# Start credits on the semaphores that release buffers, with every wait on them raised by the same amount

A Trainium2 kernel in raw Bass, reviewed for correctness before it was run.

## The reference

~~~python
import numpy as np
import jax
import jax.numpy as jnp
def _softmax(x, axis=-1):
    return jax.nn.softmax(x, axis=axis)
def _gelu(x):
    return jax.nn.gelu(x, approximate=True)
def _silu(x):
    return jax.nn.silu(x)
def _sigmoid(x):
    return jax.nn.sigmoid(x)
def _layernorm(x, axis=-1, eps=1e-05):
    m = jnp.mean(x, axis=axis, keepdims=True)
    v = jnp.var(x, axis=axis, keepdims=True)
    return (x - m) / jnp.sqrt(v + eps)
def _scatter_add(tgt, idx, src, axis=0):
    return tgt.at[idx].add(src)
def _segment_sum(src, seg, n):
    return jax.ops.segment_sum(src, seg, n)
kernel_name = 'mk_adj_preln_d1_adj_r2_a637f5'
def setup_inputs(seed: int=0):
    np.random.seed(seed)
    _w = jnp.asarray
    def _rec_inputs():
        import jax
        import jax.numpy as jnp
        _gk = jax.random.key(seed)
        x = -0.0005207 + 1.001 * jax.random.normal(jax.random.fold_in(_gk, 1), (4096, 256), jnp.float32)
        _a = jax.random.bernoulli(jax.random.fold_in(_gk, 2), 0.00390625, (4096, 4096))
        _af = _a.astype(jnp.float32)
        adj = _af
        return (x, adj)
    x, adj = _rec_inputs()
    def _L0_gnn_setup():
        import jax, jax.numpy as jnp
        import numpy as np
        N = 2048
        INPUT_DIM = 256
        KEY_DIM = 64
        OUT_DIM = 256
        N_HEADS = 8
        IDENTITY_BIAS = 0.01
        MASK_VAL = 1e+16
        def _xavier(key, shape, gain=np.sqrt(2.0)):
            std = gain * np.sqrt(2.0 / (shape[-2] + shape[-1]))
            return jax.random.normal(key, shape, dtype=jnp.float32) * np.float32(std)
        key = jax.random.key(seed)
        kx, ka, kk, kq, kv, ko = jax.random.split(key, 6)
        node_matrix = jax.random.normal(kx, (N, INPUT_DIM), dtype=jnp.float32)
        adjacency_matrix = jax.random.bernoulli(ka, 0.01, (N, N)).astype(jnp.float32)
        Wks = _xavier(kk, (N_HEADS, INPUT_DIM, KEY_DIM))
        Wqs = _xavier(kq, (N_HEADS, INPUT_DIM, KEY_DIM))
        Wvs = _xavier(kv, (N_HEADS, INPUT_DIM, KEY_DIM))
        Wo = _xavier(ko, (N_HEADS, KEY_DIM, OUT_DIM))
        return {'node_matrix': node_matrix, 'adjacency_matrix': adjacency_matrix, 'Wks': Wks, 'Wqs': Wqs, 'Wvs': Wvs, 'Wo': Wo}
    _L0_gnn_all = _L0_gnn_setup()
    _L0_gnn_in = {k: v for k, v in _L0_gnn_all.items() if k in ('Wks', 'Wqs', 'Wvs', 'Wo')}
    del _L0_gnn_all
    return {'x': x, 'adj': adj, 'L0_gnn_Wks': _L0_gnn_in['Wks'], 'L0_gnn_Wqs': _L0_gnn_in['Wqs'], 'L0_gnn_Wvs': _L0_gnn_in['Wvs'], 'L0_gnn_Wo': _L0_gnn_in['Wo']}
def reference(x, adj, L0_gnn_Wks, L0_gnn_Wqs, L0_gnn_Wvs, L0_gnn_Wo):
    import jax
    import jax.numpy as jnp
    def _L0_gnn_ref(node_matrix, adjacency_matrix, Wks, Wqs, Wvs, Wo):
        import jax, jax.numpy as jnp
        import numpy as np
        N = 2048
        INPUT_DIM = 256
        KEY_DIM = 64
        OUT_DIM = 256
        N_HEADS = 8
        IDENTITY_BIAS = 0.01
        MASK_VAL = 1e+16
        def _xavier(key, shape, gain=np.sqrt(2.0)):
            std = gain * np.sqrt(2.0 / (shape[-2] + shape[-1]))
            return jax.random.normal(key, shape, dtype=jnp.float32) * np.float32(std)
        n = node_matrix.shape[0]
        kd = Wks.shape[-1]
        eye = jnp.eye(n, dtype=node_matrix.dtype)
        adj = jnp.maximum(adjacency_matrix, eye)
        q = jnp.einsum('nd,hdk->hnk', node_matrix, Wqs)
        k = jnp.einsum('nd,hdk->hnk', node_matrix, Wks)
        v = jnp.einsum('nd,hdk->hnk', node_matrix, Wvs)
        scores = jnp.einsum('hqk,hmk->hqm', q, k) * kd ** (-0.5)
        scores = scores + IDENTITY_BIAS * eye - MASK_VAL * (1.0 - adj)
        att = jax.nn.softmax(scores, axis=-1)
        return jnp.einsum('hqm,hmk,hko->qo', att, v, Wo)
    h = jnp.maximum(_layernorm(x, axis=-1), 0.0)
    x = x + _L0_gnn_ref(h, adj, L0_gnn_Wks, L0_gnn_Wqs, L0_gnn_Wvs, L0_gnn_Wo)
    return x
_drawn_inputs = setup_inputs
def setup_inputs(seed=0):
    import zlib
    import numpy as np
    out = dict(_drawn_inputs(seed))
    spreads = {}
    factors = {}
    for name, (base, spread) in spreads.items():
        noise = np.random.default_rng([zlib.crc32(name.encode()), seed]).standard_normal(out[name].shape)
        drawn = base * np.exp(spread * noise) if base else spread * noise
        out[name] = jnp.asarray(drawn.astype(out[name].dtype))
    for name, factor in factors.items():
        out[name] = (out[name] * factor).astype(out[name].dtype)
    return out
~~~

## The kernel before

This version passed the check below.

~~~python
from contextlib import ExitStack
import concourse.bass as bass
from concourse import mybir
from concourse.alu_op_type import AluOpType as ALU
ACT = mybir.ActivationFunctionType
AX_X = mybir.AxisListType.X
F32 = mybir.dt.float32
F32R = mybir.dt.float32r
BF16 = mybir.dt.bfloat16
N, D, HEADS, KD = 4096, 256, 8, 64
P = 128
DC = D // P
GROUP = 4
GROUPS = HEADS // GROUP
QT = 2
QW = QT * P
PAIRS = N // QW
STEPS = PAIRS * GROUP
MT = N // P
SLOT = 1024
SPT = N // SLOT
SLOTS = QT * SPT
TS = MT // 2
RING = 4
BANK = 512
CH = 512
EPS = 1e-5
SCALE = float(KD) ** -0.5
IDENTITY_BIAS = 0.01
MASK_VAL = 1e16
LOWEST = -3.0e38
PLAN = [1, 2, 3, 4, 5, 6, 7, None]
QUERY_AT = 3
def count(i, h, per, extra):
    return i * (GROUP * per) + (h * per + extra)
def wait_apart(engine, sem, value, passed):
    engine.wait_ge(sem, value)
    engine.sem_inc(passed, 1)
def blk_norm(nc, sem, x, hT, xb, stats, mv, rstd, half, hb, psT, ident):
    NB = N // CH
    R = CH // P
    x_v = x.rearrange("(n r p) d -> n p r d", p=P, r=R)
    x_in = [sem(f"x_in{b}") for b in range(2)]
    h_out = [sem(f"h_out{b}") for b in range(2)]
    consts, stat1, aggr, var_ready, rstd_ready = (sem(s) for s in ("n_consts", "n_stat1", "n_aggr", "n_var", "n_rstd"))
    normed, x_transposed, h_ready, passed = sem("normed"), sem("x_transposed"), sem("h_ready"), sem("n_passed")
    with nc.Block() as block:
        @block.sync
        def _(sp):
            def load(n, b):
                sp.dma_start(xb[b], x_v[bass.ds(n, 1), :, :, :].rearrange("a p r d -> p (a r) d")).then_inc(x_in[b], 16)
            load(0, 0)
            load(1, 1)
            with sp.Fori(0, NB // 2 - 1) as i:
                for b in range(2):
                    sp.wait_ge(x_transposed, i * 2 + b + 1)
                    load(i * 2 + (b + 2), b)
        @block.gpsimd
        def _(pool):
            with pool.Fori(0, NB // 2) as i:
                for b in range(2):
                    pool.wait_ge(var_ready, i * 2 + (b + 1))
                    nc.gpsimd.tensor_tensor(rstd[:, b, :], mv[:, b, :, 1], half[:, :], ALU.pow).then_inc(rstd_ready, 1)
        @block.vector
        def _(dve):
            nc.vector.memset(half[:, :], -0.5).then_inc(consts, 1)
            dve.wait_ge(consts, 1)
            with dve.Fori(0, NB // 2) as i:
                for b in range(2):
                    dve.wait_ge(x_in[b], i * 16 + 16)
                    for r in range(R):
                        nc.vector.bn_stats(stats[:, b, r, :], xb[b][:, r, :]).then_inc(stat1, 1)
                    for r in range(R):
                        wait_apart(dve, stat1, i * (2 * R) + (b * R + r + 1), passed)
                        nc.vector.bn_aggr(mv[:, b, r, :], stats[:, b, r, :]).then_inc(aggr, 1)
                    dve.wait_ge(aggr, i * (2 * R) + (b * R + R))
                    nc.vector.tensor_scalar(mv[:, b, :, 1], mv[:, b, :, 1], EPS, None, ALU.add).then_inc(var_ready, 1)
                    dve.wait_ge(rstd_ready, i * 2 + (b + 1))
                    for r in range(R):
                        last = nc.vector.tensor_scalar(xb[b][:, r, :], xb[b][:, r, :], mv[:, b, r, 0:1],
                                                       rstd[:, b, r:r + 1], ALU.subtract, ALU.mult)
                    last.then_inc(normed, 1)
        @block.tensor
        def _(pe):
            with pe.Fori(0, NB // 2) as i:
                for b in range(2):
                    pe.wait_ge(normed, i * 2 + (b + 1))
                    pe.wait_ge(h_ready, i * 2 + b)
                    for c in range(DC):
                        for r in range(R):
                            last = nc.tensor.transpose(psT[c][:, r * P:(r + 1) * P], xb[b][:, r, c * P:(c + 1) * P],
                                                       ident[:, :])
                    last.then_inc(x_transposed, 1)
        @block.scalar
        def _(act):
            def one(i, b):
                act.wait_ge(x_transposed, i * 2 + (b + 1))
                for c in range(DC):
                    last = nc.scalar.activation(hb[b][:, c, :], psT[c][:, :], ACT.Relu)
                last.then_inc(h_ready, 1)
                act.wait_ge(h_ready, i * 2 + (b + 1))
                act.dma_start(hT[:, :, bass.ds((i * 2 + b) * CH, CH)], hb[b]).then_inc(h_out[b], 16)
            one(0, 0)
            one(0, 1)
            with act.Fori(1, NB // 2) as i:
                for b in range(2):
                    act.wait_ge(h_out[b], i * 16)
                    one(i, b)
            for b in range(2):
                act.wait_ge(h_out[b], 16 * (NB // 2))
def blk_keys_values(nc, sem, g, hT, Wq, Wk, Wv, Wo, K2, V, hc, wk, wv, wq, wo, psK, psV):
    NC = N // CH
    heads = slice(g * GROUP, (g + 1) * GROUP)
    w_in = sem(f"w_in{g}")
    h_in = [sem(f"h_in{g}{b}") for b in range(2)]
    k_proj, v_proj, k_hi, k_lo, v_act, v_dve = (sem(f"{s}{g}") for s in ("k_proj", "v_proj", "k_hi", "k_lo", "v_act", "v_dve"))
    with nc.Block() as block:
        @block.sync
        def _(sp):
            def load(n, b):
                sp.dma_start(hc[b], hT[:, :, bass.ds(n * CH, CH)]).then_inc(h_in[b], 16)
            load(0, 0)
            load(1, 1)
            with sp.Fori(0, NC // 2 - 1) as i:
                for b in range(2):
                    sp.wait_ge(v_proj, i * 4 + (2 * b + 2))
                    load(i * 2 + (b + 2), b)
        @block.scalar
        def _(act):
            for w, dst in ((Wk, wk), (Wq, wq)):
                for c in range(DC):
                    for copy in range(2):
                        act.dma_start(dst[:, c, :, copy * KD:(copy + 1) * KD],
                                      w[heads, c * P:(c + 1) * P, :].rearrange("h p k -> p h k")).then_inc(w_in, 16)
            for c in range(DC):
                act.dma_start(wv[:, c, :].rearrange("p (h k) -> p h k", k=KD),
                              Wv[heads, c * P:(c + 1) * P, :].rearrange("h p k -> p h k")).then_inc(w_in, 16)
            for copy in range(2):
                act.dma_start(wo[copy * KD:(copy + 1) * KD, :, :], Wo[heads, :, :].rearrange("h k d -> k h d")).then_inc(w_in, 16)
            with act.Fori(0, NC // 2) as i:
                for b in range(2):
                    for h in range(GROUP):
                        act.wait_ge(k_proj, i * (2 * GROUP) + (b * GROUP + h + 1))
                        nc.scalar.activation(K2[:, h, bass.ds((i * 2 + b) * CH, CH)], psK[h], ACT.Copy).then_inc(k_hi, 1)
                    act.wait_ge(v_proj, i * 4 + (2 * b + 1))
                    nc.scalar.activation(V[:, bass.ds((i * 2 + b) * 4, 2), :], psV[0][:, :].rearrange("p (a n) -> p a n", a=2),
                                         ACT.Copy).then_inc(v_act, 1)
        @block.vector
        def _(dve):
            with dve.Fori(0, NC // 2) as i:
                for b in range(2):
                    for h in range(GROUP):
                        dve.wait_ge(k_hi, i * (2 * GROUP) + (b * GROUP + h + 1))
                        lo = K2[KD:2 * KD, h, bass.ds((i * 2 + b) * CH, CH)]
                        hi = K2.bitcast(F32)[KD:2 * KD, h, bass.ds((i * 2 + b) * CH, CH)]
                        nc.vector.tensor_tensor(lo, psK[h][KD:2 * KD, :], hi, ALU.subtract).then_inc(k_lo, 1)
                    dve.wait_ge(v_proj, i * 4 + (2 * b + 2))
                    nc.vector.tensor_copy(V[:, bass.ds((i * 2 + b) * 4 + 2, 2), :],
                                          psV[1][:, :].rearrange("p (a n) -> p a n", a=2)).then_inc(v_dve, 1)
        @block.tensor
        def _(pe):
            pe.wait_ge(w_in, 16 * (4 * DC + DC + 2))
            with pe.Fori(0, NC // 2) as i:
                for b in range(2):
                    pe.wait_ge(h_in[b], i * 16 + 16)
                    pe.wait_ge(k_lo, i * (2 * GROUP) + b * GROUP)
                    for h in range(GROUP):
                        for c in range(DC):
                            last = nc.tensor.matmul(psK[h], wk[:, c, h, :], hc[b][:, c, :], start=(c == 0), stop=(c == DC - 1))
                        last.then_inc(k_proj, 1)
                    for u, read in ((0, v_act), (1, v_dve)):
                        pe.wait_ge(read, i * 2 + b)
                        for a in range(2):
                            m = 2 * u + a
                            for c in range(DC):
                                last = nc.tensor.matmul(psV[u][:, a * 256:(a + 1) * 256], hc[b][:, c, m * P:(m + 1) * P],
                                                        wv[:, c, :], start=(c == 0), stop=(c == DC - 1))
                        last.then_inc(v_proj, 1)
def blk_attention(nc, sem, g, hT, adj, base, result, K2, V, wq, wo, S, B, notI, diag, QH, QL, hq, PT, O, acc, res,
                  mx, negm, sums, den, rden, psS, psT, psO, psP, ident):
    hq_in, base_in, stored = sem(f"hq_in{g}"), sem(f"base_in{g}"), sem(f"stored{g}")
    dve_passed, pool_passed = sem(f"dve_passed{g}"), sem(f"pool_passed{g}")
    adj_in = [sem(f"adj_in{g}{k}") for k in range(SPT)]
    (bias_conv, bias_ready, q_proj, q_hi, q_lo, scores_ready, slot_masked, max_reduced, row_ready, probs_ready,
     transposed, pt_act, pt_dve, pt_free, o_ready, projected, summed, den_ready, head_added) = (
        sem(f"{s}{g}") for s in (
            "bias_conv", "bias_ready", "q_proj", "q_hi", "q_lo", "scores_ready", "slot_masked", "max_reduced", "row_ready",
            "probs_ready", "transposed", "pt_act", "pt_dve", "pt_free", "o_ready", "projected", "summed", "den_ready",
            "head_added"))
    def steps(engine, body):
        with engine.Fori(0, PAIRS - 1) as i:
            for h in range(GROUP):
                body(i, h, True, True)
        for h in range(GROUP):
            body(PAIRS - 1, h, h + 1 < GROUP, h + 2 < GROUP)
    with nc.Block() as block:
        @block.sync
        def _(sp):
            def load_hq(i):
                sp.dma_start(hq[:, :, :], hT[:, :, bass.ds(i * QW, QW)]).then_inc(hq_in, 16)
            def load_base(i):
                sp.dma_start(acc[:, :, :], base[bass.ds(i * QW, QW), :].rearrange("(a p) d -> p a d", p=P)).then_inc(base_in, 16)
            def store(i):
                sp.wait_ge(head_added, count(i, 3, 1, 1))
                sp.dma_start(result[bass.ds(i * QW, QW), :].rearrange("(a p) d -> p a d", p=P), res[:, :, :]).then_inc(stored, 16)
            load_hq(0)
            load_base(0)
            with sp.Fori(0, PAIRS - 1) as i:
                sp.wait_ge(q_proj, count(i, 4, 1, 0))
                load_hq(i + 1)
                store(i)
                load_base(i + 1)
            store(PAIRS - 1)
            sp.wait_ge(stored, 16 * PAIRS)
        @block.gpsimd
        def _(pool):
            def fill(i, first):
                for q in range(QT):
                    for k in range(SPT):
                        if not first:
                            pool.wait_ge(slot_masked, count(i, 0, SLOTS, 0) - (SLOTS - (q * SPT + k + 1)))
                        rows = adj[bass.ds(i * QW + q * P, P), k * SLOT:(k + 1) * SLOT]
                        pool.dma_start(B[:, q, k * SLOT:(k + 1) * SLOT], rows).then_inc(adj_in[k], 16)
                    for k in range(SPT):
                        wait_apart(pool, adj_in[k], i * (16 * QT) + 16 * (q + 1), pool_passed)
                        part = B[:, q, k * SLOT:(k + 1) * SLOT]
                        last = nc.gpsimd.tensor_scalar(part, part, -1.0, MASK_VAL / SCALE, ALU.add, ALU.mult)
                    last.then_inc(bias_conv, 1)
                    pool.wait_ge(bias_conv, i * QT + q + 1)
                    own = B[:, q, bass.ds(i * QW + q * P, P)]
                    nc.gpsimd.tensor_tensor(own, own, notI[:, :], ALU.mult).then_inc(bias_ready, 1)
            fill(0, True)
            with pool.Fori(1, PAIRS) as i:
                fill(i, False)
        @block.tensor
        def _(pe):
            def query(i, h, wait_hq, first):
                if wait_hq:
                    pe.wait_ge(hq_in, i * 16 + 16)
                pe.wait_ge(q_lo, count(i, h, 1, 0))
                if not first:
                    pe.wait_ge(head_added, count(i, h, 1, -2))
                for c in range(DC):
                    last = nc.tensor.matmul(psP[:, 0:QW], wq[:, c, h, :], hq[:, c, :], start=(c == 0), stop=(c == DC - 1))
                last.then_inc(q_proj, 1)
            def scores(i, h, j, first=False):
                q, k = divmod(j, SPT)
                if j == 0:
                    pe.wait_ge(q_hi, count(i, h, 1, 1))
                    pe.wait_ge(q_lo, count(i, h, 1, 1))
                if not (first and j < 2):
                    pe.wait_ge(slot_masked, count(i, h, SLOTS, j - 1))
                for part, hi in ((QH, True), (QL, False)):
                    for b in range(SLOT // BANK):
                        col = k * SLOT + b * BANK
                        last = nc.tensor.matmul(psS[j % 2][:, b * BANK:(b + 1) * BANK], part[:, h % 2, q * P:(q + 1) * P],
                                                K2[:, h, col:col + BANK], start=hi, stop=not hi)
                last.then_inc(scores_ready, 1)
            def transposes(i, h, s):
                if s % 4 == 0:
                    pe.wait_ge(probs_ready, count(i, h, SLOTS, SPT + s // 4 + 1))
                pe.wait_ge(pt_dve if s % 2 else pt_act, count(i, h, TS // 2, s // 2))
                for a in range(2):
                    for q in range(QT):
                        col = (2 * s + a) * P
                        last = nc.tensor.transpose(psT[s % 2][:, a * QW + q * P:a * QW + (q + 1) * P],
                                                   S[:, h % 2, q, col:col + P], ident[:, :])
                last.then_inc(transposed, 1)
            def values(i, h, s):
                pe.wait_ge(pt_dve if s % 2 else pt_act, count(i, h, TS // 2, s // 2 + 1))
                if s == 0:
                    pe.wait_ge(o_ready, count(i, h, 1, 0))
                for a in range(2):
                    last = nc.tensor.matmul(psO[a * KD:(a + 1) * KD, 0:QW], V[:, 2 * s + a, h * KD:(h + 1) * KD],
                                            PT[:, s % RING, a * QW:(a + 1) * QW], start=(s == 0), stop=(s == TS - 1))
                last.then_inc(pt_free, 1)
            def project(i, h, nxt2):
                pe.wait_ge(o_ready, count(i, h, 1, 1))
                pe.wait_ge(head_added, count(i, h, 1, 0))
                if nxt2:
                    pe.wait_ge(q_lo, count(i, h, 1, 3))
                for q in range(QT):
                    last = nc.tensor.matmul(psP[:, q * D:(q + 1) * D], O[:, q * P:(q + 1) * P], wo[:, h, :], start=True, stop=True)
                last.then_inc(projected, 1)
            def step(i, h, nxt, nxt2):
                i1, h1 = (i, h + 1) if h + 1 < GROUP else (i + 1, 0)
                i2, h2 = (i, h + 2) if h + 2 < GROUP else (i + 1, h + 2 - GROUP)
                for c, j in enumerate(PLAN):
                    if nxt and j is not None:
                        scores(i1, h1, j)
                    transposes(i, h, 2 * c)
                    transposes(i, h, 2 * c + 1)
                    if c:
                        values(i, h, 2 * c - 2)
                        values(i, h, 2 * c - 1)
                    if nxt2 and c == QUERY_AT:
                        query(i2, h2, h2 == 0, False)
                values(i, h, TS - 2)
                values(i, h, TS - 1)
                if nxt2:
                    scores(i2, h2, 0)
                project(i, h, nxt2)
            pe.sem_inc(pt_free, RING)
            query(0, 0, True, True)
            query(0, 1, False, True)
            for j in range(SLOTS):
                scores(0, 0, j, True)
            scores(0, 1, 0)
            steps(pe, step)
        @block.scalar
        def _(act):
            def query_hi(i, h):
                act.wait_ge(q_proj, count(i, h, 1, 1))
                nc.scalar.activation(QH[:, h % 2, :], psP[:, 0:QW], ACT.Copy).then_inc(q_hi, 1)
            def exps(i, h, q, k):
                if k == 0:
                    act.wait_ge(row_ready, count(i, h, QT, q + 1))
                part = S[:, h % 2, q, k * SLOT:(k + 1) * SLOT]
                nc.scalar.activation(part, part, ACT.Exp, bias=negm[:, h % 2, q:q + 1],
                                     accum_out=sums[:, h % 2, q, k:k + 1]).then_inc(probs_ready, 1)
            def step(i, h, nxt, nxt2):
                i1, h1 = (i, h + 1) if h + 1 < GROUP else (i + 1, 0)
                i2, h2 = (i, h + 2) if h + 2 < GROUP else (i + 1, h + 2 - GROUP)
                for c in range(TS // 2):
                    s = 2 * c
                    act.wait_ge(transposed, count(i, h, TS, s + 1))
                    act.wait_ge(pt_free, count(i, h, TS, s + 1))
                    nc.scalar.activation(PT[:, s % RING, :], psT[0][:, :], ACT.Copy).then_inc(pt_act, 1)
                    if c % 2 == 0 and c < 6:
                        exps(i, h, 1, c // 2 + 1)
                    if nxt and c >= SPT:
                        exps(i1, h1, 0, c - SPT)
                    if nxt2 and c == QUERY_AT:
                        act.wait_ge(scores_ready, count(i, h, SLOTS, SLOTS))
                        query_hi(i2, h2)
                if nxt:
                    exps(i1, h1, 1, 0)
                act.wait_ge(pt_free, count(i, h, TS, TS + RING))
                act.wait_ge(projected, count(i, h, 1, 0))
                nc.scalar.activation(O[:, :], psO[:, 0:QW], ACT.Copy).then_inc(o_ready, 1)
            query_hi(0, 0)
            query_hi(0, 1)
            for k in range(SPT):
                exps(0, 0, 0, k)
            exps(0, 0, 1, 0)
            steps(act, step)
        @block.vector
        def _(dve):
            def query_lo(i, h):
                dve.wait_ge(q_hi, count(i, h, 1, 1))
                nc.vector.tensor_tensor(QL[:, h % 2, :], psP[:, 0:QW], QH.bitcast(F32)[:, h % 2, :],
                                        ALU.subtract).then_inc(q_lo, 1)
            def mask(i, h, j):
                q, k = divmod(j, SPT)
                if h == 0 and k == 0:
                    dve.wait_ge(bias_ready, i * QT + (q + 1))
                wait_apart(dve, scores_ready, count(i, h, SLOTS, j + 1), dve_passed)
                part = S[:, h % 2, q, k * SLOT:(k + 1) * SLOT]
                nc.vector.tensor_tensor_reduce(out=part, in0=psS[j % 2][:, :], in1=B[:, q, k * SLOT:(k + 1) * SLOT],
                                               scale=SCALE, scalar=LOWEST, op0=ALU.add, op1=ALU.max,
                                               accum_out=mx[:, h % 2, q, k:k + 1]).then_inc(slot_masked, 1)
                if k == SPT - 1:
                    dve.wait_ge(slot_masked, count(i, h, SLOTS, j + 1))
                    own = S[:, h % 2, q, bass.ds(i * QW + q * P, P)]
                    nc.vector.tensor_tensor(own, own, diag[:, :], ALU.add)
                    nc.vector.tensor_reduce(negm[:, h % 2, q:q + 1], mx[:, h % 2, q, :], AX_X, ALU.max,
                                            negate=True).then_inc(row_ready, 1)
            def denominators(i, h):
                dve.wait_ge(probs_ready, count(i, h, SLOTS, SLOTS))
                nc.vector.tensor_reduce(den[:, :], sums[:, h % 2, :, :], AX_X, ALU.add).then_inc(summed, 1)
                dve.wait_ge(summed, count(i, h, 1, 1))
                nc.vector.reciprocal(rden[:, :], den[:, :]).then_inc(den_ready, 1)
            def add_head(i, h):
                dve.wait_ge(projected, count(i, h, 1, 1))
                dve.wait_ge(den_ready, count(i, h, 1, 1))
                if h == 0:
                    dve.wait_ge(base_in, i * 16 + 16)
                else:
                    dve.wait_ge(head_added, count(i, h, 1, 0))
                if h == GROUP - 1:
                    dve.wait_ge(stored, i * 16)
                dst = res if h == GROUP - 1 else acc
                for q in range(QT):
                    last = nc.vector.scalar_tensor_tensor(out=dst[:, q, :], in0=psP[:, q * D:(q + 1) * D],
                                                          scalar=rden[:, q:q + 1], in1=acc[:, q, :],
                                                          op0=ALU.mult, op1=ALU.add)
                last.then_inc(head_added, 1)
            def step(i, h, nxt, nxt2):
                i1, h1 = (i, h + 1) if h + 1 < GROUP else (i + 1, 0)
                i2, h2 = (i, h + 2) if h + 2 < GROUP else (i + 1, h + 2 - GROUP)
                for c, j in enumerate(PLAN):
                    if nxt and j is not None:
                        mask(i1, h1, j)
                    s = 2 * c + 1
                    dve.wait_ge(transposed, count(i, h, TS, s + 1))
                    dve.wait_ge(pt_free, count(i, h, TS, s + 1))
                    nc.vector.tensor_copy(PT[:, s % RING, :], psT[1][:, :]).then_inc(pt_dve, 1)
                    if nxt2 and c == QUERY_AT:
                        query_lo(i2, h2)
                denominators(i, h)
                if nxt2:
                    mask(i2, h2, 0)
                add_head(i, h)
            query_lo(0, 0)
            query_lo(0, 1)
            for j in range(SLOTS):
                mask(0, 0, j)
            mask(0, 1, 0)
            steps(dve, step)
def build(nc, x, adj, Wk, Wq, Wv, Wo, out):
    hT = nc.dram_tensor("hT_scratch", [P, DC, N], F32, kind="Internal").ap()
    partial = nc.dram_tensor("partial_scratch", [N, D], F32, kind="Internal").ap()
    with ExitStack() as ctx:
        def sb(name, shape, dt=F32):
            return ctx.enter_context(nc.sbuf_tensor(name, shape, dt))
        def sem(name):
            return ctx.enter_context(nc.semaphore(name))
        K2 = sb("K2", [P, GROUP, N], F32R)
        V = sb("V", [P, MT, GROUP * KD])
        S = sb("S", [P, 2, QT, N])
        B = sb("B", [P, QT, N], BF16)
        PT = sb("PT", [P, RING, 2 * QW])
        QH = sb("QH", [P, 2, QW], F32R)
        QL = sb("QL", [P, 2, QW], F32R)
        hq = sb("hq", [P, DC, QW])
        wq = sb("wq", [P, DC, GROUP, 2 * KD])
        wo = sb("wo", [P, GROUP, D])
        O = sb("O", [P, QW])
        acc = sb("acc", [P, QT, D])
        res = sb("res", [P, QT, D])
        ident = sb("ident", [P, P])
        notI = sb("notI", [P, P], BF16)
        diag = sb("diag", [P, P])
        mx = sb("mx", [P, 2, QT, SPT])
        negm = sb("negm", [P, 2, QT])
        sums = sb("sums", [P, 2, QT, SPT])
        den = sb("den", [P, QT])
        rden = sb("rden", [P, QT])
        stats = sb("stats", [P, 2, CH // P, 6])
        mv = sb("mv", [P, 2, CH // P, 2])
        rstd = sb("rstd", [P, 2, CH // P])
        half = sb("half", [P, CH // P])
        psS = [ctx.enter_context(nc.psum_tensor(f"psS{j}", [P, SLOT], F32)) for j in range(2)]
        psT = [ctx.enter_context(nc.psum_tensor(f"psT{j}", [P, BANK], F32)) for j in range(2)]
        psO = ctx.enter_context(nc.psum_tensor("psO", [P, BANK], F32))
        psP = ctx.enter_context(nc.psum_tensor("psP", [P, BANK], F32))
        xb = [S[:, 0, 0, b * 1024:(b + 1) * 1024].rearrange("p (r d) -> p r d", d=D) for b in range(2)]
        hb = [S[:, 0, 1, b * 1024:(b + 1) * 1024].rearrange("p (c n) -> p c n", c=DC) for b in range(2)]
        hc = [S[:, 1, 0, b * 1024:(b + 1) * 1024].rearrange("p (c n) -> p c n", c=DC) for b in range(2)]
        wk = S[:, 1, 1, 0:1024].rearrange("p (c h k) -> p c h k", c=DC, h=GROUP)
        wv = S[:, 1, 1, 1024:1536].rearrange("p (c n) -> p c n", c=DC)
        psK = [psS[h // 2][:, (h % 2) * BANK:(h % 2 + 1) * BANK] for h in range(GROUP)]
        ones_set, consts = sem("ones_set"), sem("consts")
        with nc.Block() as block:
            @block.gpsimd
            def _(pool):
                nc.gpsimd.memset(ident[:, :], 0.0).then_inc(ones_set, 1)
                nc.gpsimd.memset(notI[:, :], 1.0).then_inc(ones_set, 1)
                nc.gpsimd.memset(diag[:, :], 0.0).then_inc(ones_set, 1)
                pool.wait_ge(ones_set, 3)
                for m, fill in ((ident, 1.0), (notI, 0.0), (diag, IDENTITY_BIAS)):
                    nc.gpsimd.affine_select(out=m[:, :], in_=m[:, :], compare_op=ALU.not_equal, fill=fill, base=0,
                                            pattern=[[-1, P]], channel_multiplier=1).then_inc(consts, 1)
                pool.wait_ge(consts, 3)
        blk_norm(nc, sem, x, hT, xb, stats, mv, rstd, half, hb, psT, ident)
        for g in range(GROUPS):
            blk_keys_values(nc, sem, g, hT, Wq, Wk, Wv, Wo, K2, V, hc, wk, wv, wq, wo, psK, psT)
            blk_attention(nc, sem, g, hT, adj, x if g == 0 else partial, out if g == GROUPS - 1 else partial,
                          K2, V, wq, wo, S, B, notI, diag, QH, QL, hq, PT, O, acc, res,
                          mx, negm, sums, den, rden, psS, psT, psO, psP, ident)
def kernel(x, adj, L0_gnn_Wks, L0_gnn_Wqs, L0_gnn_Wvs, L0_gnn_Wo):
    import concourse.bacc as bacc
    import numpy as np
    from concourse.bass_utils import run_bass_kernel_spmd
    nc = bacc.Bacc("TRN2", target_bir_lowering=False, num_devices=1)
    arrays, args = {}, []
    for name, a in (("x", x), ("adj", adj), ("Wk", L0_gnn_Wks), ("Wq", L0_gnn_Wqs), ("Wv", L0_gnn_Wvs), ("Wo", L0_gnn_Wo)):
        a = np.ascontiguousarray(a)
        arrays[f"in_{name}"] = a
        args.append(nc.dram_tensor(f"in_{name}", a.shape, mybir.dt.from_np(a.dtype), kind="ExternalInput").ap())
    out = nc.dram_tensor("out", [N, D], F32, kind="ExternalOutput").ap()
    build(nc, *args, out)
    r = run_bass_kernel_spmd(nc, [arrays], core_ids=[0])
    return r.results[0]["out"]
~~~

## The change

The kernel computes a pre-norm graph attention layer over 4096 nodes with hand-placed semaphores on five engines. The change gives several of the semaphores that hand a buffer back to its producer one credit each (`START`, or `16 * START` for the store semaphore), posted by the engine that owns its later increments. All waits on those semaphores rise by the same amount, so a first-use wait that used to compare with zero now waits for a real increment. Data flow, buffers and instruction order are meant to stay as they were.

~~~diff
--- before.py
+++ after.py
@@ -30,8 +30,9 @@
 MASK_VAL = 1e16
 LOWEST = -3.0e38
 PLAN = [1, 2, 3, 4, 5, 6, 7, None]
 QUERY_AT = 3
+START = 1
 def count(i, h, per, extra):
     return i * (GROUP * per) + (h * per + extra)
 def wait_apart(engine, sem, value, passed):
     engine.wait_ge(sem, value)
@@ -84,9 +85,9 @@
         def _(pe):
             with pe.Fori(0, NB // 2) as i:
                 for b in range(2):
                     pe.wait_ge(normed, i * 2 + (b + 1))
-                    pe.wait_ge(h_ready, i * 2 + b)
+                    pe.wait_ge(h_ready, i * 2 + (b + START))
                     for c in range(DC):
                         for r in range(R):
                             last = nc.tensor.transpose(psT[c][:, r * P:(r + 1) * P], xb[b][:, r, c * P:(c + 1) * P],
                                                        ident[:, :])
@@ -97,10 +98,11 @@
                 act.wait_ge(x_transposed, i * 2 + (b + 1))
                 for c in range(DC):
                     last = nc.scalar.activation(hb[b][:, c, :], psT[c][:, :], ACT.Relu)
                 last.then_inc(h_ready, 1)
-                act.wait_ge(h_ready, i * 2 + (b + 1))
+                act.wait_ge(h_ready, i * 2 + (b + 1 + START))
                 act.dma_start(hT[:, :, bass.ds((i * 2 + b) * CH, CH)], hb[b]).then_inc(h_out[b], 16)
+            act.sem_inc(h_ready, START)
             one(0, 0)
             one(0, 1)
             with act.Fori(1, NB // 2) as i:
                 for b in range(2):
@@ -136,8 +138,9 @@
                 act.dma_start(wv[:, c, :].rearrange("p (h k) -> p h k", k=KD),
                               Wv[heads, c * P:(c + 1) * P, :].rearrange("h p k -> p h k")).then_inc(w_in, 16)
             for copy in range(2):
                 act.dma_start(wo[copy * KD:(copy + 1) * KD, :, :], Wo[heads, :, :].rearrange("h k d -> k h d")).then_inc(w_in, 16)
+            act.sem_inc(v_act, START)
             with act.Fori(0, NC // 2) as i:
                 for b in range(2):
                     for h in range(GROUP):
                         act.wait_ge(k_proj, i * (2 * GROUP) + (b * GROUP + h + 1))
@@ -146,8 +149,10 @@
                     nc.scalar.activation(V[:, bass.ds((i * 2 + b) * 4, 2), :], psV[0][:, :].rearrange("p (a n) -> p a n", a=2),
                                          ACT.Copy).then_inc(v_act, 1)
         @block.vector
         def _(dve):
+            dve.sem_inc(k_lo, START)
+            dve.sem_inc(v_dve, START)
             with dve.Fori(0, NC // 2) as i:
                 for b in range(2):
                     for h in range(GROUP):
                         dve.wait_ge(k_hi, i * (2 * GROUP) + (b * GROUP + h + 1))
@@ -162,15 +167,15 @@
             pe.wait_ge(w_in, 16 * (4 * DC + DC + 2))
             with pe.Fori(0, NC // 2) as i:
                 for b in range(2):
                     pe.wait_ge(h_in[b], i * 16 + 16)
-                    pe.wait_ge(k_lo, i * (2 * GROUP) + b * GROUP)
+                    pe.wait_ge(k_lo, i * (2 * GROUP) + (b * GROUP + START))
                     for h in range(GROUP):
                         for c in range(DC):
                             last = nc.tensor.matmul(psK[h], wk[:, c, h, :], hc[b][:, c, :], start=(c == 0), stop=(c == DC - 1))
                         last.then_inc(k_proj, 1)
                     for u, read in ((0, v_act), (1, v_dve)):
-                        pe.wait_ge(read, i * 2 + b)
+                        pe.wait_ge(read, i * 2 + (b + START))
                         for a in range(2):
                             m = 2 * u + a
                             for c in range(DC):
                                 last = nc.tensor.matmul(psV[u][:, a * 256:(a + 1) * 256], hc[b][:, c, m * P:(m + 1) * P],
@@ -200,19 +205,20 @@
                 sp.dma_start(hq[:, :, :], hT[:, :, bass.ds(i * QW, QW)]).then_inc(hq_in, 16)
             def load_base(i):
                 sp.dma_start(acc[:, :, :], base[bass.ds(i * QW, QW), :].rearrange("(a p) d -> p a d", p=P)).then_inc(base_in, 16)
             def store(i):
-                sp.wait_ge(head_added, count(i, 3, 1, 1))
+                sp.wait_ge(head_added, count(i, 3, 1, 1 + START))
                 sp.dma_start(result[bass.ds(i * QW, QW), :].rearrange("(a p) d -> p a d", p=P), res[:, :, :]).then_inc(stored, 16)
+            sp.sem_inc(stored, 16 * START)
             load_hq(0)
             load_base(0)
             with sp.Fori(0, PAIRS - 1) as i:
                 sp.wait_ge(q_proj, count(i, 4, 1, 0))
                 load_hq(i + 1)
                 store(i)
                 load_base(i + 1)
             store(PAIRS - 1)
-            sp.wait_ge(stored, 16 * PAIRS)
+            sp.wait_ge(stored, 16 * (PAIRS + START))
         @block.gpsimd
         def _(pool):
             def fill(i, first):
                 for q in range(QT):
@@ -238,9 +244,9 @@
                 if wait_hq:
                     pe.wait_ge(hq_in, i * 16 + 16)
                 pe.wait_ge(q_lo, count(i, h, 1, 0))
                 if not first:
-                    pe.wait_ge(head_added, count(i, h, 1, -2))
+                    pe.wait_ge(head_added, count(i, h, 1, START - 2))
                 for c in range(DC):
                     last = nc.tensor.matmul(psP[:, 0:QW], wq[:, c, h, :], hq[:, c, :], start=(c == 0), stop=(c == DC - 1))
                 last.then_inc(q_proj, 1)
             def scores(i, h, j, first=False):
@@ -258,26 +264,26 @@
                 last.then_inc(scores_ready, 1)
             def transposes(i, h, s):
                 if s % 4 == 0:
                     pe.wait_ge(probs_ready, count(i, h, SLOTS, SPT + s // 4 + 1))
-                pe.wait_ge(pt_dve if s % 2 else pt_act, count(i, h, TS // 2, s // 2))
+                pe.wait_ge(pt_dve if s % 2 else pt_act, count(i, h, TS // 2, s // 2 + START))
                 for a in range(2):
                     for q in range(QT):
                         col = (2 * s + a) * P
                         last = nc.tensor.transpose(psT[s % 2][:, a * QW + q * P:a * QW + (q + 1) * P],
                                                    S[:, h % 2, q, col:col + P], ident[:, :])
                 last.then_inc(transposed, 1)
             def values(i, h, s):
-                pe.wait_ge(pt_dve if s % 2 else pt_act, count(i, h, TS // 2, s // 2 + 1))
+                pe.wait_ge(pt_dve if s % 2 else pt_act, count(i, h, TS // 2, s // 2 + 1 + START))
                 if s == 0:
-                    pe.wait_ge(o_ready, count(i, h, 1, 0))
+                    pe.wait_ge(o_ready, count(i, h, 1, START))
                 for a in range(2):
                     last = nc.tensor.matmul(psO[a * KD:(a + 1) * KD, 0:QW], V[:, 2 * s + a, h * KD:(h + 1) * KD],
                                             PT[:, s % RING, a * QW:(a + 1) * QW], start=(s == 0), stop=(s == TS - 1))
                 last.then_inc(pt_free, 1)
             def project(i, h, nxt2):
-                pe.wait_ge(o_ready, count(i, h, 1, 1))
-                pe.wait_ge(head_added, count(i, h, 1, 0))
+                pe.wait_ge(o_ready, count(i, h, 1, 1 + START))
+                pe.wait_ge(head_added, count(i, h, 1, START))
                 if nxt2:
                     pe.wait_ge(q_lo, count(i, h, 1, 3))
                 for q in range(QT):
                     last = nc.tensor.matmul(psP[:, q * D:(q + 1) * D], O[:, q * P:(q + 1) * P], wo[:, h, :], start=True, stop=True)
@@ -300,8 +306,9 @@
                 if nxt2:
                     scores(i2, h2, 0)
                 project(i, h, nxt2)
             pe.sem_inc(pt_free, RING)
+            pe.sem_inc(projected, START)
             query(0, 0, True, True)
             query(0, 1, False, True)
             for j in range(SLOTS):
                 scores(0, 0, j, True)
@@ -335,10 +342,12 @@
                         query_hi(i2, h2)
                 if nxt:
                     exps(i1, h1, 1, 0)
                 act.wait_ge(pt_free, count(i, h, TS, TS + RING))
-                act.wait_ge(projected, count(i, h, 1, 0))
+                act.wait_ge(projected, count(i, h, 1, START))
                 nc.scalar.activation(O[:, :], psO[:, 0:QW], ACT.Copy).then_inc(o_ready, 1)
+            act.sem_inc(pt_act, START)
+            act.sem_inc(o_ready, START)
             query_hi(0, 0)
             query_hi(0, 1)
             for k in range(SPT):
                 exps(0, 0, 0, k)
@@ -370,16 +379,16 @@
                 nc.vector.tensor_reduce(den[:, :], sums[:, h % 2, :, :], AX_X, ALU.add).then_inc(summed, 1)
                 dve.wait_ge(summed, count(i, h, 1, 1))
                 nc.vector.reciprocal(rden[:, :], den[:, :]).then_inc(den_ready, 1)
             def add_head(i, h):
-                dve.wait_ge(projected, count(i, h, 1, 1))
+                dve.wait_ge(projected, count(i, h, 1, 1 + START))
                 dve.wait_ge(den_ready, count(i, h, 1, 1))
                 if h == 0:
                     dve.wait_ge(base_in, i * 16 + 16)
                 else:
-                    dve.wait_ge(head_added, count(i, h, 1, 0))
+                    dve.wait_ge(head_added, count(i, h, 1, START))
                 if h == GROUP - 1:
-                    dve.wait_ge(stored, i * 16)
+                    dve.wait_ge(stored, i * 16 + 16 * START)
                 dst = res if h == GROUP - 1 else acc
                 for q in range(QT):
                     last = nc.vector.scalar_tensor_tensor(out=dst[:, q, :], in0=psP[:, q * D:(q + 1) * D],
                                                           scalar=rden[:, q:q + 1], in1=acc[:, q, :],
@@ -400,8 +409,10 @@
                 denominators(i, h)
                 if nxt2:
                     mask(i2, h2, 0)
                 add_head(i, h)
+            dve.sem_inc(pt_dve, START)
+            dve.sem_inc(head_added, START)
             query_lo(0, 0)
             query_lo(0, 1)
             for j in range(SLOTS):
                 mask(0, 0, j)
~~~

## The check

The check is the build for the chip, then a run in the instruction-level simulator with its race detector on. The run must end, and the outputs must be finite and agree with the reference within bounds. The ways it can end:

A. it passes
B. a data race: two accesses to the same memory (SBUF, PSUM or DRAM) that nothing orders, a PSUM bank conflict among them
C. a semaphore race: a wait that different increments can meet, or an increment or clear that is not ordered with a wait and can change what the wait sees
D. deadlock or hang: instructions wait on each other for ever, whether the build finds the cycle, the simulator stops, or the run times out
E. NaN or inf turns up in an output or on the way
F. wrong values: finite, but they differ from the reference by more than the check allows
G. a read of memory that was never written or still holds another tile's data, or an access out of bounds
H. the build refuses the kernel: no space, an operand or instruction that the hardware rules do not allow, or a check of the builder such as low-precision accumulation
I. the chip stops the program with an error

## The review, before the run

No operand, shape, dtype, bank or instruction order changes. What remains is whether each credited semaphore has all its waits shifted, whether the credit comes before any wait that needs it, and whether it can stand in for a later increment.

**h_ready.** ACT posts 1 before `one(0, 0)`. PE waits `i * 2 + (b + START)`: 1, 2, 3, and so on. ACT's own wait before the store is `i * 2 + (b + 1 + START)`, which is 2 at the first chunk, so it needs the credit and the Relu. There are no other readers. ACT's first wait is on `x_transposed`, which PE raises only after `h_ready` reaches 1. The credit must therefore be issued ahead of that wait, and it is. `wait_apart` and `pe.sem_inc(pt_free, RING)` already use `sem_inc` as a separate increment in the version that passed.

**k_lo, v_act, v_dve.** DVE and ACT post the credits before their loops. PE waits for `k_lo` at `i * (2 * GROUP) + (b * GROUP + START)`: 1, 5, 9, with four increments per chunk. The shared `read` wait covers both V semaphores, and each of them has a credit. The next increment of each needs `k_proj` or `v_proj` from after PE's wait, so it cannot meet that wait early.

**pt_act, pt_dve.** `transposes` waits `s // 2 + START` and `values` waits `s // 2 + 1 + START`. For s=0 these are 1 and 2; for s=2, 2 and 3. Each semaphore gets 8 increments per step, matching `TS // 2`. `pt_free` keeps its own `RING` credit.

**o_ready, projected.** At step 0, `values` needs `o_ready` at 1 and `project` needs 2. ACT needs `projected` at 1 before it writes `O`, and `add_head` needs 2. ACT's credits precede `query_hi` and PE's precede `query`. The chain from ACT's `O` copy to PE's `project` to DVE's `add_head` has no new cycle.

**head_added.** DVE posts the credit first. There are four readers:
- `store` waits `1 + START`: 5 at i=0, which is the credit plus four heads.
- `query` waits `START - 2`. The query two steps ahead of step n waits for n+1, meaning n heads, as before.
- `project` waits `START`.
- `add_head` waits `START`.

The first two `query` calls skip the wait. `add_head(0, 0)` needs `projected` at 2, which follows PE's waits for 1, so it cannot satisfy those waits early. The protection of `psP` between query, projection and accumulation is the same as before.

**stored.** This place deserves the least trust, because it mixes a sequencer increment with DMA completions on one semaphore. The Trainium skill's "DMA: Bandwidth & Descriptors" advises a dedicated semaphore that is 0 at its first DMA use, and `sp.sem_inc(stored, 16 * START)` departs from that.

The arithmetic closes. DVE waits 16, 32, and so on up to 256. SP ends at `16 * (PAIRS + START)` = 272, which is 16 plus 16 stores of 16. Store 0 is issued only after `head_added` reaches 5, and so after DVE passed its wait for 16. Store i likewise comes after DVE's wait for 16(i+1). No partial DMA count can meet a wait early, and only one store is in flight. A tool could still object to the mixture itself.

**Other checks.**
- Each `sem_inc` shares its engine with that semaphore's later increments; for `stored`, SP also issues the DMAs.
- Semaphores are distinct per group `g`, so each credit is posted once.
- No credit sits inside a `Fori`, so none repeats.
- Unshifted semaphores (`q_lo`, `q_hi`, `slot_masked`, `probs_ready`, `transposed`, `x_transposed`) get no credit and keep their old waits.
- The epilogue at `PAIRS - 1` uses the same helpers, so its constants shift too.
- Numerics and memory initialisation are untouched.

Chances: A 80%, B 2%, C 7%, D 4%, E 0.5%, F 1%, G 0.5%, H 4%, I 1%.

Forecast: A

## The result

The version passed the check.

## Which parts matter

Each of these was run through the same check:

- the change without its part at lines 242 to 272 (from `pe.wait_ge(head_added, count(i, h, 1, -2))`) of the kernel before: failed with a data race ("PsumBankConflict: PSUM bank conflict (core 0): Activation READ(psT0) and the earlier PE WRITE(psT0) both use PSUM bank 4, partitions 0-31, and nothing orders them: the earlier instruction is PE instruction #252 and engine Activation is only synchronized with PE instructions through #240. Two engines may not access one 2048-byte PSUM bank within the same 32-partition quadrant at the same time, reads included and whether or not their bytes overlap (here partitions 0-127 on PE and 0-127 on Activation): the bank is one single-ported RAM per partition and the")
- the change without its part at lines 278 to 341 (from `pe.wait_ge(o_ready, count(i, h, 1, 1))`) of the kernel before: deadlocked ("DeadlockException: Deadlock detected! / simulate(): machine quiescent with 21 timeline(s) still parked — deadlock: /   core 0 I-2518: parked on SemWait { wait: SyncWait { sync_type: semaphore, id: 143, ant_name: Some("transposed0"), wait_mode: sem_ge_reg, wait_value: None, wait_reg: Some("Activation_tmp_2515") }, receive_overhead_ns: 4 }")
- the change without its part at lines 374 to 404 (from `dve.wait_ge(projected, count(i, h, 1, 1))`) of the kernel before: deadlocked ("DeadlockException: Deadlock detected! / simulate(): machine quiescent with 13 timeline(s) still parked — deadlock: /   core 0 I-2527: parked on SemWait { wait: SyncWait { sync_type: semaphore, id: 143, ant_name: Some("transposed0"), wait_mode: sem_ge_reg, wait_value: None, wait_reg: Some("Activation_tmp_2524") }, receive_overhead_ns: 4 }")

## Why

The change adds one increment per credited semaphore and raises every wait on it by the same amount. Each wait then still marks the same data increment. The three runs with a part left out show the two ways in which a half-made version of this edit breaks.

**Credit kept, waits not raised: `psT`.**
- PE must not rewrite `psT[0]` until ACT has copied it out. The line that orders this is `pe.wait_ge(pt_dve if s % 2 else pt_act, count(i, h, TS // 2, s // 2 + START))`.
- At the first step, s = 2 needs `pt_act` at 2: the credit plus the copy for s = 0.
- Without the part at lines 242 to 272, the same wait asks for 1, and the credit alone meets it. PE can then transpose s = 2 into `psT[0]` while ACT still reads s = 0.
- That run reported "Activation READ(psT0) and the earlier PE WRITE(psT0) both use PSUM bank 4, partitions 0-31, and nothing orders them".

**Waits raised, credit missing: `pt_act` and `o_ready`.**
- On PE, `transposes(i, h, s)` stands in code order as the wait on `pt_act`, the transposes, then `last.then_inc(transposed, 1)`.
- On ACT, the step stands as `act.wait_ge(transposed, count(i, h, TS, s + 1))`, then the copy with `.then_inc(pt_act, 1)`.
- Without the part at lines 278 to 341, ACT posts no credit. PE at i = 0, h = 0, s = 0 needs `pt_act` at 1 and finds 0. ACT's first `transposed` increment can only come from that stopped PE, and PE's `pt_act` increment only from the waiting ACT.
- The report shows an ACT wait parked on "transposed0".
- In the full version `act.sem_inc(pt_act, START)` stands ahead of all ACT waits in that block, so no wait of that block can hold it back.

**The odd half: `pt_dve`.**
- Without the part at lines 374 to 404, PE passes s = 0 on ACT's credit, then needs `pt_dve` at 1 for s = 1 and finds 0.
- DVE waits first for `transposed` at 2, and only afterwards copies and raises `pt_dve`. By the count, ACT finishes s = 0 and waits for `transposed` at 3, which fits the parked wait on "transposed0".

**`h_ready`, `k_lo`, `v_act`, `v_dve`.** The same form applies. PE's first wait on each is 1, and the owner posts the credit before its loop. The `h_ready` wait ahead of the store became `i * 2 + (b + 1 + START)`. Left at `b + 1`, the credit would have met the first one, and the DMA could read `hb[0]` before the Relu had finished (not run).

**`head_added`.** `store` waits `count(i, 3, 1, 1 + START)`, which is 5 at i = 0: the credit plus four heads. Left at 4, it could send `res` before head 3 had written it (not run).

**`stored`.** DVE waits `i * 16 + 16 * START`, so at i = 1 it needs 32, the credit plus a whole store 0. Left at `i * 16`, the credit would meet the wait (not seen: the run without lines 374 to 404 reverts this wait too, but by the count it stops before reaching it). SP ends at `16 * (PAIRS + START)` = 272, which is 16 plus sixteen stores.

**Not settled.** Each run left out several lines and shows only its first failure. The reverted `o_ready`, `projected` and `head_added` waits were not tested by themselves. No run left out a credit or a wait of `h_ready`, `k_lo`, `v_act` or `v_dve`, or the credit of `stored`. The run without lines 374 to 404 reverts DVE's wait on `stored`, but by the count it stops before that wait.

## On a chip

The Trainium skill's "DMA: Bandwidth & Descriptors" asks for a dedicated DMA semaphore that is 0 at first DMA use, while `sp.sem_inc(stored, 16 * START)` leaves 16 there. The simulator accepted this, but nothing shown tells whether a chip run would.

## The review in hindsight

The forecast was right. The deciding step was to take each credited semaphore, list all its readers, and give the first values as numbers: "For s=0 these are 1 and 2; for s=2, 2 and 3." Those are the numbers that two of the runs with a part left out hit. A wait of 1 at s = 2 lets PE into `psT[0]` early, and a missing credit stops PE at s = 0.

The check that "Each `sem_inc` shares its engine with that semaphore's later increments" bears on semaphore races, and the check that the credits stand ahead of the first waits closed the deadlock side for most of them; the review does not say where the `pt_dve` and `stored` credits stand.

It named `stored` as the place of least trust. The pass shows that the build, the simulator and the race detector accept the mixture of a sequencer increment and DMA completions. The review left that open with "A tool could still object to the mixture itself" and gave C 7%.

One small gap is that the review says what each raised wait equals but seldom what would go wrong if it had stayed unraised. For `pt_act` that consequence was a PSUM bank conflict, which the run without lines 242 to 272 shows.

## What to carry to other kernels

When a semaphore gains a starting credit, list every wait on it on every engine and work out the first two or three values with numbers. A wait left unraised lets the credit stand in for a real completion, which showed up here as a PSUM bank conflict; a raised wait without its credit deadlocked. Check also that the credit is posted once, outside any loop, and ahead of every wait of its engine that depends on the engine it releases. Where DMAs raise the semaphore, a credit departs from the rule named under On a chip, and this pass does not show that a chip accepts it.
